# A change to a kernel

A Trainium2 kernel in raw Bass. Each change is traced through the code before it is run; then its result is given, and at the end why.

## The inputs

The reference program's inputs, by name, type and shape:

~~~text
x: float32 [4, 256, 256]
ctx_2048: float32 [4, 256, 256]
mask_Bx1xS2_ff0: float32 [4, 1, 256]
mask_BxSxS2_ff0: float32 [4, 256, 256]
L0_attn_Wq: float32 [256, 3072]
L0_attn_Wkv_a: float32 [256, 128]
L0_attn_kv_norm_w: float32 [64]
L0_attn_Wkv_b: float32 [64, 4096]
L0_attn_Wo: float32 [2048, 256]
L0_ffn_W: float32 [256, 256]
L0_ffn_gate_w: float32 [8, 256]
L0_ffn_A: float32 [8, 16, 256]
L0_ffn_B: float32 [8, 256, 16]
L1_attn_Wq: float32 [256, 2048]
L1_attn_Wk: float32 [256, 128]
L1_attn_Wv: float32 [256, 128]
L1_attn_Wo: float32 [2048, 256]
L1_xattn_Wq: float32 [256, 256]
L1_xattn_bq: float32 [256]
L1_xattn_Wkv: float32 [256, 512]
L1_xattn_bkv: float32 [512]
L1_xattn_Wp: float32 [256, 256]
L1_xattn_bp: float32 [256]
L1_ffn_lut: float32 [16]
L1_ffn_gate_idx: int32 [688, 256]
L1_ffn_up_idx: int32 [688, 256]
L1_ffn_down_idx: int32 [256, 688]
L2_attn_pre_norm_w: float32 [256]
L2_attn_w_a: float32 [256, 256]
L2_attn_w_i: float32 [256, 256]
L2_attn_w_v: float32 [256, 256]
L2_attn_out_proj_w: float32 [256, 256]
L2_attn_decay_bias: float32 [256]
L2_attn_ffn_norm_w: float32 [256]
L2_attn_w_gate_up: float32 [256, 2048]
L2_attn_w_down: float32 [1024, 256]
L2_xattn_w: float32 [256]
L2_xattn_u: float32 [256]
L2_ffn_gate_w: float32 [1024, 256]
L2_ffn_gate_b: float32 [1024]
L2_ffn_val_w: float32 [1024, 256]
L2_ffn_val_b: float32 [1024]
L2_ffn_out_w: float32 [256, 1024]
L2_ffn_out_b: float32 [256]
L3_attn_w_qkv: float32 [256, 768]
L3_attn_b_qkv: float32 [768]
L3_attn_w_out: float32 [256, 256]
L3_attn_b_out: float32 [256]
L3_xattn_wq: float32 [256, 256]
L3_xattn_bq: float32 [256]
L3_xattn_wk: float32 [256, 256]
L3_xattn_bk: float32 [256]
L3_xattn_wv: float32 [256, 256]
L3_xattn_bv: float32 [256]
L3_xattn_wo: float32 [256, 256]
L3_xattn_bo: float32 [256]
L3_ffn_W1: float32 [7, 256, 256]
L3_ffn_Wg: float32 [7, 256, 256]
L3_ffn_W2: float32 [7, 256, 256]
L3_ffn_Ws1: float32 [256, 256]
L3_ffn_Wsg: float32 [256, 256]
L3_ffn_Ws2: float32 [256, 256]
L3_ffn_gate_w: float32 [256, 7]
L3_ffn_gate_b: float32 [7]
L3_ffn_biases: float32 [7]
~~~

## The kernel

This version passes the check below. Parts that the changes do not touch are left out, as marked.

~~~python
import math
import numpy as np
import concourse.bass as bass
from concourse import mybir
from concourse.alu_op_type import AluOpType as ALU
ACT = mybir.ActivationFunctionType
AX = mybir.AxisListType
F32 = mybir.dt.float32
BF16 = mybir.dt.bfloat16
F16 = mybir.dt.float16
I16 = mybir.dt.int16
U8 = mybir.dt.uint8
I32 = mybir.dt.int32
U32 = mybir.dt.uint32
P = 128
NB, S, D = 4, 256, 256
TB = S // P
NT = NB * TB
CB = TB * D
KH = D // P
H = 16
LN_EPS = 1e-5
MAGIC = 12582912.0
# ... lines 24 to 30 left out
INTER = 688
LUT = 16
NJ1 = -(-INTER // P)
# ... lines 34 to 38 left out
HG, GROUPS = 4, H // 4
UNITS = GROUPS * NB * 2
MEET = "meet"
class Signal:
    def __init__(self, nc, name, step=1):
        self.sem, self.step, self.n, self.at = nc.alloc_semaphore(name), step, 0, {}
    def up(self, *key):
        self.n += self.step
        if key:
            self.at[key] = self.n
        return self.sem, self.step
    def all(self, *key):
        self.at[key] = self.n
    def now(self):
        return self.sem, self.n
def emit(programs, meet):
    asked = {p: next(p) for p in programs}
    while asked:
        moved = False
        for p in list(asked):
            while p in asked and asked[p] is not MEET and tuple(asked[p][1:]) in asked[p][0].at:
                signal, *key = asked[p]
                moved = True
                try:
                    asked[p] = p.send((signal.sem, signal.at[tuple(key)]))
                except StopIteration:
                    del asked[p]
        if asked and all(x is MEET for x in asked.values()):
# ... lines 67 to 83 left out
    for out, src in moves:
# ... lines 85 to 99 left out
def build(nc, d, out):
    t, v, a, g, sp = nc.tensor, nc.vector, nc.scalar, nc.gpsimd, nc.sync
    everyone = [mybir.EngineType.Pool, mybir.EngineType.Activation, mybir.EngineType.PE,
                mybir.EngineType.DVE, mybir.EngineType.SP]
    def signal(name, step=1):
        return Signal(nc, name, step)
    pair = [nc.alloc_psum_tensor(f"banks{i}{i + 1}", [P, 1024], F32) for i in (0, 2, 4)]
    rest_ = [nc.alloc_psum_tensor(f"bank{i}", [P, 512], F32) for i in range(6, 8)]
    banks = [Bank(x[:, c * 512:(c + 1) * 512]) for x in pair for c in range(2)] + [Bank(x) for x in rest_]
# ... lines 109 to 119 left out
    ones = sb("ones", P)
    iota8 = sb("iota8", 8)
    xt = sb("normed_t", KH * NB * S)
    tiny = sb("tiny", 256)
    stat = sb("stat", 6 * NT)
    small = sb("small", 64)
    big_a = sb("big_a", 4096)
# ... lines 127 to 137 left out
    W = {}
    def views(n):
        ar = Cut(arena_a if n in (0, 3, 6, 9, 11) else arena_b)
        if n == 0:
            W["wkva"], W["knw"], W["rope_c"], W["rope_s"] = ar.take(KH * 128), ar.take(LORA), ar.take(TB * HR), ar.take(TB * HR)
            W["wq0"], W["wfo"], W["tri"], W["otb0"] = ar.take(KH * H * 128), ar.take(8 * D), ar.take(P, BF16), ar.take(1024)
            tmp = Cut(arena_b)
# ... lines 145 to 187 left out
    x_in = [signal(f"token_load{b}", 16) for b in range(NB)]
    id_in, ctx_t_in, ctx_in = signal("identity_load", 16), signal("context_t_load", 16), signal("context_load", 16)
    rope_in = signal("rope_weight_load", 16)
    fold_q_in = [signal(f"query_fold_load{gg}", 16) for gg in range(GROUPS)]
    fold_o_in = [signal(f"output_fold_load{gg}", 16) for gg in range(GROUPS)]
# ... lines 193 to 199 stand in the diff
        if n == 0:
            sp.dma_start(W["wkva"], d["L0_wkva"]).then_inc(*up())
            sp.dma_start(W["knw"], rows("L0_attn_kv_norm_w", LORA)).then_inc(*up())
# ... lines 203 to 259 left out
    def load_last(n):
        up = loaded[11].up
# ... lines 262 to 265 left out
        if n == NE3 + 1:
            sp.dma_start(W["gw11"], d["L3f_gate"]).then_inc(*up())
            sp.dma_start(W["gb11"], rows("L3_ffn_gate_b", NE3)).then_inc(*up())
# ... lines 269 to 277 stand in the diff
    added = signal("residual_added")
    def xt_of(s, b):
        return (xt_a if b % 2 else xt_v, s, b)
    def lhs(x_t, i, k):
        return x_t[:, k * NB * S + i * P:k * NB * S + (i + 1) * P]
    AHEAD = dict(zip(("l0a", "l0x", "l0f", "l1a", "l1x", "l1f", "l2a", "l2x", "l2f", "l3a", "l3x", "l3f"),
                     ("setup", "l0a", "l0x", "l0f", "l1a", "l1x", "l1f", "l2a", "l2x", "l2f", "l3a", "l3x")))
    nm = tiny[:, 0:8]
    def rsqrt_gpsimd(dst, src, factor, more):
        g.tensor_scalar(dst, src, factor, more, ALU.mult, ALU.add).then_inc(*gs.up())
        g.wait_ge(*gs.now())
        return g.tensor_tensor(dst, dst, halves[:, 0:dst.shape[1]], ALU.pow)
    def norm_gpsimd(s, batches=range(NB)):
        for b in batches:
            c = slice(b * TB, (b + 1) * TB)
            mean, var = (mv.rearrange("p (t k) -> p k t", k=2)[:, k, c] for k in range(2))
            g.wait_ge(*(yield vs, AHEAD[s], "statistics", b))
            rsqrt_gpsimd(rs[:, c], var, 1.0, LN_EPS).then_inc(*gs.up(s, "rstd", b))
            g.tensor_scalar(nm[:, c], mean, -1.0, 0.0, ALU.mult, ALU.add).then_inc(*gs.up())
            g.wait_ge(*gs.now())
            g.tensor_tensor(nm[:, c], nm[:, c], rs[:, c], ALU.mult).then_inc(*gs.up(s, "scale", b))
    def copied_t(b, src, half=False):
# ... lines 300 to 304 left out
    def turned_scalar(s, b, bank_of):
        a.wait_ge(*(yield turned, s, b))
        a.copy(*copied_t(b, banks[bank_of(b)].f)).then_inc(*xt_a.up(s, b))
    def norm_vector(s, nf, bank_of=None, batches=range(NB)):
# ... lines 309 to 315 left out
    def norm_scalar(s, nf, bank_of=None, batches=range(NB), both=False):
        for b in batches:
            a.wait_ge(*(yield gs, s, "scale", b))
            for i in range(2 * b + (not both), 2 * b + 2):
                ins = a.activation(nf[:, i * D:(i + 1) * D], x[:, i * D:(i + 1) * D], ACT.Identity,
                                   scale=rs[:, i:i + 1], bias=nm[:, i:i + 1])
            ins.then_inc(*normed_a.up(s, b))
            if bank_of and b % 2:
                yield from turned_scalar(s, b, bank_of)
# ... lines 325 to 327 left out
    def norm_tensor(s, nf, bank_of, batches=range(NB), by_scalar=False):
        for b in batches:
# ... lines 330 to 332 left out
            if b >= 2:
                t.wait_ge(*(yield (xt_a, s, b - 2) if by_scalar else xt_of(s, b - 2)))
# ... lines 335 to 339 left out
    def high(b):
# ... lines 341 to 347 left out
    def finish(s, b, y):
        v.tensor_tensor(x_of(b), y, x_of(b), ALU.add).then_inc(*added.up(s, b))
        v.wait_ge(*added.now())
# ... lines 351 to 385 left out
    def some(steps, n):
        for _ in range(n):
            answer = None
            while True:
                try:
                    asks = steps.send(answer)
                except StopIteration:
                    return
                if asks is None:
                    break
                answer = yield asks
    q_made, q_lora, q_turns, q_rope = signal("q_projected"), signal("q_lora_copied"), signal("q_turning"), signal("q_rotated")
    q_in_psum, q_t_v, q_t_a = signal("q_turned"), signal("q_t_by_vector"), signal("q_t_by_scalar")
    scored, neg_max, exped = signal("scores"), signal("negated_maxima"), signal("exponentials")
# ... lines 400 to 425 left out
    def probability_turns_tensor(A, n):
        for hh in range(2):
            t.wait_ge(*(yield exped, A.s, n, hh))
# ... lines 429 to 431 left out
            turns(t, id_f, [(banks[4 + hh].f[:, z * P:(z + 1) * P], e[:, A.ko[i] + j * P:A.ko[i] + (j + 1) * P])
                            for z, (i, j) in enumerate(A.blocks)]).then_inc(*p_in_psum.up(A.s, n, hh))
# ... lines 434 to 450 left out
    def maxima_vector(A, n):
        for hh in range(2):
            m = A.mx[n % 2][:, 2 * hh:2 * hh + 2]
            v.wait_ge(*(yield scored, A.s, n, hh))
            if n >= 2:
                v.wait_ge(*(yield exped, A.s, n - 2, 1))
            if A.causal:
                for i in range(TB):
                    v.tensor_reduce(m[:, i:i + 1], score_bank(n, hh)[:, A.ko[i]:A.ko[i] + A.kw[i]], AX.X, ALU.max).then_inc(*vs.up())
            else:
                v.tensor_reduce(m, score_bank(n, hh).rearrange("p (t k) -> p t k", t=TB), AX.X, ALU.max).then_inc(*vs.up())
            v.wait_ge(*vs.now())
            v.tensor_scalar(m, m, -A.scale, None, ALU.mult).then_inc(*neg_max.up(A.s, n, hh))
    def exponentials_scalar(A, n, src_of=score_bank):
        k = n % 2
        for hh in range(2):
            e, src = A.eb[(2 * n + hh) % len(A.eb)], src_of(n, hh)
# ... lines 468 to 470 left out
            if n >= 2:
                a.wait_ge(*(yield vs, A.s, "sums", n - 2))
# ... lines 473 to 476 left out
            ins.then_inc(*exped.up(A.s, n, hh))
    shared = signal("shares")
    def sums_vector(A, n):
        v.wait_ge(*(yield exped, A.s, n, 1))
        if n >= 2:
            v.wait_ge(*(yield shared, A.s, n - 2, 1))
        v.reciprocal(A.rl[n % 2], A.ls[n % 2]).then_inc(*vs.up(A.s, "sums", n))
    def shares_gpsimd(A, n):
        g.wait_ge(*(yield vs, A.s, "sums", n))
# ... lines 486 to 491 left out
    def share_turns_tensor(A, n):
        for hh in range(2):
# ... lines 494 to 497 left out
            turns(t, id_f, [(banks[4 + hh].f[:, z * P:(z + 1) * P], e[:, A.ko[i] + j * P:A.ko[i] + (j + 1) * P])
                            for z, (i, j) in enumerate(A.blocks)]).then_inc(*p_in_psum.up(A.s, n, hh))
# ... lines 500 to 507 left out
    def heads_vector(A, n, dst, src):
# ... lines 509 to 511 left out
        v.tensor_copy(dst, src).then_inc(*o_t_v.up(A.s, n))
# ... lines 513 to 533 left out
    def l0_attention():
# ... lines 535 to 543 left out
        nf = big_a[:, 0:NB * CB]
# ... lines 545 to 662 left out
        def vector():
# ... lines 664 to 710 left out
            back = lut_vector(chunks)
# ... lines 712 to 804 left out
        def gpsimd():
# ... lines 806 to 819 left out
            back = lut_gpsimd(chunks)
# ... lines 821 to 879 left out
    def l0_cross():
        s = "l0x"
        nf = big_a[:, 0:NB * CB]
# ... lines 883 to 888 left out
        def tensor():
            yield from cross_values_tensor(s, [0])
            t.wait_ge(*(yield vs, s, "largest"))
            turns(t, id_f, [(top[0:1, 0:P], largest)]).then_inc(*ts.up(s, "largest turned"))
            t.wait_ge(*(yield vs, s, "largest of all"))
            t.matmul(top[:, P:P + 1], ones[0:1, :], top_of_all, start=True, stop=True).then_inc(*ts.up(s, "largest everywhere"))
            yield from cross_values_tensor(s, range(1, 2 * KH))
            t.wait_ge(*(yield loaded[1], "all"))
            t.wait_ge(*(yield vs, s, "row"))
            for b in range(NB):
                t.wait_ge(*(yield as_, s, "v", b))
                t.matmul(banks[4 + b].f.rearrange("p (t c) -> p t c", t=TB), row,
                         W["bias1"][0:1, b * D:(b + 1) * D].rearrange("p (o c) -> p o c", o=1).broadcast_to([1, TB, D]), start=True, stop=False)
                t.wait_ge(*(yield vs, s, "fp8", b))
                token_turns(banks[b].h, xq[:, b * CB:(b + 1) * CB], id_b).then_inc(*turned.up(s, b))
                t.wait_ge(*(yield xt_a, s, b))
                for i in range(TB):
                    ins = products(t, banks[4 + b].f[:, i * D:(i + 1) * D],
                                   [(lhs(xqt, b * TB + i, k), cq[:, b * CB + k * D:b * CB + (k + 1) * D]) for k in range(KH)], start=False, stop=i == TB - 1)
                ins.then_inc(*ts.up(s, b))
# ... lines 909 to 950 left out
        def scalar():
            yield from norm_scalar(s, l0x_nf, None, [3])
            yield from cross_values_scalar(s)
            for b in range(NB):
                a.wait_ge(*(yield turned, s, b))
                a.copy(xqt.rearrange("p (k c) -> p k c", k=KH)[:, :, b * S:(b + 1) * S],
                       banks[b].h[:, 0:KH * S].rearrange("p (k c) -> p k c", k=KH)).then_inc(*xt_a.up(s, b))
            yield from norm_scalar("l0f", nf, None, [0, 1])
            yield from turned_scalar("l0f", 1, low)
            yield from norm_scalar("l0f", nf, None, [2, 3])
            yield from turned_scalar("l0f", 3, low)
# ... lines 962 to 1031 left out
    def l0_ffn():
# ... lines 1033 to 1037 left out
        G_ = Gates(w, lg, E0, 2)
        nf = big_a[:, 0:NB * CB]
# ... lines 1040 to 1080 left out
        def vector():
            for b in range(NB):
                v.wait_ge(*(yield ts, s, "low", b))
                v.tensor_copy(lg[:, b * 16:(b + 1) * 16].rearrange("p (t c) -> p t c", t=TB), hb[b][:, :, P:]).then_inc(*vs.up())
            yield from some(gates_vector(G_, s), 4)
            v.tensor_scalar(G_.wm, G_.wm, LORA_ALPHA, None, ALU.mult).then_inc(*vs.up())
            v.wait_ge(*vs.now())
            for b in range(NB + 1):
                if b >= 2:
                    yield from norm_vector("l1a", nf, None, [b - 2])
                if b < NB:
                    if b >= 2:
                        v.wait_ge(*(yield ts, s, "turned", b - 2))
                    for i in range(TB):
                        ins = v.tensor_tensor(hw[b % 2][:, i * P:(i + 1) * P].rearrange("p (e r) -> p e r", e=E0),
                                              hb[b][:, i, 0:P].rearrange("p (e r) -> p e r", e=E0),
                                              bcast(G_.wm[:, (b * TB + i) * 8:(b * TB + i + 1) * 8].rearrange("p (e o) -> p e o", o=1), R0), ALU.mult)
                    ins.then_inc(*vs.up(s, "weighed", b))
                if b:
                    v.wait_ge(*(yield ts, s, "out", b - 1))
                    finish(s, b - 1, banks[6 + (b - 1) % 2].f)
                if b in (2, 4):
                    yield from turned_vector("l1a", b - 2, by_batch)
            yield MEET
        def scalar():
            yield from gates_scalar(G_, s)
            for b in range(2):
                yield from cross_keys_scalar(s, b)
            for b in range(NB + 1):
                if b < NB:
                    a.wait_ge(*(yield ts, s, "turned", b))
                    if b >= 2:
                        a.wait_ge(*(yield ts, s, "out", b - 2))
                    a.copy(hwt[b % 2], banks[b % 2].f[:, 0:TB * P]).then_inc(*as_.up(s, "hwt", b))
                if b >= 2:
                    yield from norm_scalar("l1a", nf, None, [b - 2])
                if b in (2, 3):
                    yield from cross_keys_scalar(s, b)
                if b == 3:
                    yield from turned_scalar("l1a", 1, by_batch)
            yield MEET
# ... lines 1122 to 1140 left out
    def whole_keys_vector():
        for b in range(NB):
            k_, s1, r1, ki = W["k4"][:, b * CB:(b + 1) * CB], key_scale[b][:, 0:32], key_scale[b][:, 32:64], key_whole[b % 2]
            v.tensor_reduce(s1, heads(k_), AX.X, ALU.max, apply_absolute_value=True).then_inc(*vs.up())
# ... lines 1145 to 1148 left out
            v.reciprocal(r1, s1).then_inc(*vs.up())
# ... lines 1150 to 1159 left out
            if b % 2:
                k = b // 2
                v.tensor_reduce(sv[:, k:k + 1], W["vtf"][:, k * 1024:(k + 1) * 1024], AX.X, ALU.max, apply_absolute_value=True).then_inc(*vs.up())
# ... lines 1163 to 1166 left out
        v.reciprocal(rv, sv).then_inc(*vs.up(L1X, "value_scale"))
# ... lines 1168 to 1171 left out
    def l1_attention():
# ... lines 1173 to 1175 left out
        nf, c2 = big_a[:, 0:NB * CB], Cut(big_a, NB * CB)
# ... lines 1177 to 1186 left out
        def tensor():
# ... lines 1188 to 1202 left out
            for n in range(UNITS + 6):
# ... lines 1204 to 1233 left out
                if n in (33, 35, 37):
# ... lines 1235 to 1237 left out
                    t.wait_ge(*(yield normed_a, "l1x", b))
                    token_turns(bank.f, l1x_nf[:, b * CB:(b + 1) * CB], id_f).then_inc(*turned.up("l1x", b))
            yield MEET
        def vector():
            for b in range(NB):
                if b == 1:
                    yield from norm_vector(s, nf, None, [3])
                v.wait_ge(*(yield ts, s, "v", b))
                v.tensor_copy(vt[:, b * 256:(b + 1) * 256], banks[2 + b].f[:, 0:256]).then_inc(*vs.up())
            yield MEET
            back, keys = lut_vector(chunks), whole_keys_vector()
            for n in range(UNITS + 6):
                if 0 <= n - 2 < UNITS:
                    yield from sums_vector(A, n - 2)
                if 0 <= n - 4 < UNITS:
                    u = n - 4
                    yield from heads_vector(A, u, big_a[:, u // 2 % 2 * 1024 + u % 2 * 512:u // 2 % 2 * 1024 + u % 2 * 512 + 512], banks[6].f)
                if 0 <= n - 3 < UNITS:
                    yield from probability_turns_vector(A, n - 3)
                if 0 <= n - 1 < UNITS:
                    yield from maxima_vector(A, n - 1)
                if 0 <= n - 1 < UNITS:
                    yield from some(back, 2)
                if n >= 4:
                    yield from some(keys, 1)
                if 0 <= n - 6 and n % 2 == 0:
                    yield from heads_product_vector(A, (n - 6) // 2)
            yield MEET
        def scalar():
# ... lines 1267 to 1273 left out
            for n in range(UNITS + 7):
                if n in (32, 34, 36):
                    yield from norm_scalar("l1x", l1x_nf, None, [(n - 32) // 2], both=True)
                if n in (34, 36, 38):
                    b = (n - 34) // 2
                    a.wait_ge(*(yield turned, "l1x", b))
                    a.copy(*copied_t(b, A.bank01["xt", b].f)).then_inc(*xt_a.up("l1x", b))
# ... lines 1281 to 1294 left out
        def gpsimd():
            yield from norm_gpsimd(s, [3])
            yield MEET
            back = lut_gpsimd(chunks)
# ... lines 1299 to 1315 left out
    def l1_cross():
# ... lines 1317 to 1321 left out
        mx, ls, rl = wk.take(NT * H), wk.take(NT * H), [wk.take(H) for _ in range(2)]
        c = Cut(arena_a)
        kt = [c.take(NT * P, BF16) for _ in range(H // 2)]
        qt_ = [c.take(H // 2 * P, BF16) for _ in range(2)]
        ca = Cut(arena_a, c.at)
        nf = l1x_nf
# ... lines 1328 to 1334 left out
        vtf = W["vtf"]
        vq = vtf.bitcast(BF16)
        co = Cut(W["oc4"], value_cut.at)
# ... lines 1338 to 1343 stand in the diff
            return kx.rearrange("p (r i e s c) -> p i r e s c", r=H // 2, i=NT, e=2, s=4)[:, i]
        def query_slots(i):
            return qx.rearrange("p (i r e s c) -> p i r e s c", r=H // 2, i=NT, e=2, s=4)[:, i]
# ... lines 1347 to 1351 left out
        def at(n):
            return n // H, n % H
        def ended_at(n):
            return n // H if 0 <= n < N and n % H == H - 1 else None
# ... lines 1356 to 1364 left out
        def tensor():
            def queries(b):
                t.wait_ge(*(yield xt_a, s, b))
# ... lines 1368 to 1381 left out
            for n in range(N + 14):
                if n < N:
# ... lines 1384 to 1389 left out
                    if n >= 3:
                        t.wait_ge(*(yield exped, s, n - 3))
# ... lines 1392 to 1394 left out
                if 0 <= n - 7 < N:
# ... lines 1396 to 1398 left out
                    if h == 0 and i >= 2:
                        t.wait_ge(*(yield added, s, i - 2))
                    if h == 0 and i >= 3 and i % 2:
                        t.wait_ge(*(yield xt_a, "l1f", (i - 3) // 2))
# ... lines 1403 to 1407 left out
                if (i := ended_at(n - 12)) is not None:
                    t.wait_ge(*(yield o_t_a, s, i))
                    if i == 0:
                        t.wait_ge(*(yield as_, s, "weights"))
# ... lines 1412 to 1418 stand in the diff
                s1, r1 = sq[:, b * 32:(b + 1) * 32], key_scale[b][:, 32:64]
                v.wait_ge(*(yield ts, s, "q", b))
                v.tensor_reduce(s1, heads(banks[4 + b].f), AX.X, ALU.max, apply_absolute_value=True).then_inc(*vs.up())
# ... lines 1422 to 1424 left out
                v.reciprocal(r1, s1).then_inc(*vs.up())
# ... lines 1426 to 1449 left out
            for n in range(N + 14):
                if n < N:
                    z = n
                    v.wait_ge(*(yield scored, s, n))
                    v.tensor_reduce(mx[:, z:z + 1], wide[n % 3], AX.X, ALU.max).then_inc(*vs.up())
                    v.wait_ge(*vs.now())
                    v.tensor_scalar(mx[:, z:z + 1], mx[:, z:z + 1], nsq[:, z:z + 1], LN255, ALU.mult, ALU.add).then_inc(*neg_max.up(s, n))
                if (i := ended_at(n - 8)) is not None:
                    v.wait_ge(*(yield exped, s, n - 8))
                    v.reciprocal(rl[i % 2], ls[:, i * H:(i + 1) * H]).then_inc(*vs.up())
# ... lines 1460 to 1464 left out
                if (i := ended_at(n - 13)) is not None:
# ... lines 1466 to 1468 left out
                    v.tensor_tensor(x_i, out_bank(i)[:, 0:D], x_i, ALU.add).then_inc(*added.up(s, i))
                    v.wait_ge(*added.now())
                    v.bn_stats(stat[:, 6 * i:6 * i + 6], x_i).then_inc(*vs.up())
                    v.wait_ge(*vs.now())
# ... lines 1473 to 1479 stand in the diff
                    a.wait_ge(*(yield vs, s, "keys", b))
                if n == 1:
# ... lines 1482 to 1487 left out
            yield from norm_scalar(s, nf, None, [3], both=True)
# ... lines 1489 to 1491 left out
            yield from turned_scalar(s, 3, last_bank)
# ... lines 1493 to 1499 left out
            for k in range(KH):
                a.activation(wp[k], wp[k], ACT.Identity, scale=sv[:, k:k + 1]).then_inc(*as_.up(s, "weights"))
            yield MEET
            for n in range(N + 11):
                if (b := batch_ended_at(n - 17)) is not None:
                    a.wait_ge(*(yield q_t_d[b % 2], s, b))
                    yield from norm_scalar("l1f", big_a, None, [b], both=True)
                if (b := batch_ended_at(n - 20)) is not None:
                    yield from turned_scalar("l1f", b, odd_bank)
                if n < N:
# ... lines 1510 to 1512 left out
                    a.activation(eb[n % 6].bitcast(U8), wide[n % 3], ACT.Exp, bias=mx[:, n:n + 1], scale=sq[:, n:n + 1],
                                 accum_out=ls[:, n:n + 1]).then_inc(*exped.up(s, n))
                if (i := ended_at(n - 10)) is not None:
                    a.wait_ge(*(yield o_in_psum, s, i))
# ... lines 1517 to 1523 stand in the diff
                g.wait_ge(*(yield as_, s, "part", b, 1))
                for i in range(TB):
                    g.tensor_tensor(pairs(kr[b], i), pairs(kr[b], i), key_slots(b * TB + i)[:, :, :, 1, :], ALU.subtract).then_inc(*gs.up())
                gs.all(s, "rest", b)
            def spread(b):
                g.wait_ge(*(yield vs, s, "q", b))
                for i in range(TB):
                    g.tensor_scalar(query_slots(b * TB + i), pairs(qi[b], i).rearrange("p r e (o c) -> p r e o c", o=1).broadcast_to([P, H // 2, 2, 4, HD]),
# ... lines 1532 to 1541 left out
            for n in range(N):
# ... lines 1543 to 1546 left out
                                ALU.mult, ALU.add).then_inc(*gs.up(s, "whole", n))
                if n % H == 4:
                    x_i = x[:, n // H * D:(n // H + 1) * D]
# ... lines 1550 to 1556 stand in the diff
            sp.dma_start(kt[pr].rearrange("p (i c) -> p i c", i=NT), kx[:, pr * 1024:(pr + 1) * 1024], transpose=True).then_inc(*k_t_d[pr].up(s))
        def sync():
            sp.wait_ge(*(yield gs, s, "spread", 0))
# ... lines 1560 to 1565 left out
            for pr in range(3, H // 2):
                turn_keys(pr)
            for n in range(N):
                i, h = at(n)
                if h == 4 and i + 1 < NT:
                    sp.wait_ge(*(yield gs, s, "spread", (i + 1) // TB))
                    if i:
                        sp.wait_ge(*(yield scored, s, i * H - 1))
                    turn_queries(i + 1)
                sp.wait_ge(*(yield exped, s, n))
# ... lines 1576 to 1582 stand in the diff
    h_in_psum, h_t_v, h_t_a = signal("hidden_turned"), signal("hidden_t_by_vector"), signal("hidden_t_by_scalar")
    down_made = signal("down_products")
    class Gated:
        def __init__(self, s, per, groups, gates, ups, pieces, hid, down, batch, turned, emptied, pair=None):
            self.pair = pair or (lambda q: (2 * (q % 3), [(gated_, s, q - 3)] if q >= 3 else []))
# ... lines 1588 to 1595 left out
    def gated_tensor(F, between):
        for q in range(F.n + 1):
            if q < F.n:
# ... lines 1599 to 1602 left out
                pair, free = F.pair(q)
# ... lines 1604 to 1611 left out
            if q and q % F.per == 0:
                g = q // F.per - 1
                t.wait_ge(*(yield gated_, F.s, q - 1))
# ... lines 1615 to 1621 left out
    def gated_vector(F, evacuate, between, soon=False):
# ... lines 1623 to 1627 left out
        for q in range(F.n + 2):
            if soon:
                yield from evacuated(q)
            if q < F.n:
                pair = F.pair(q)[0]
# ... lines 1633 to 1637 left out
                ins.then_inc(*gated_.up(F.s, q))
# ... lines 1639 to 1641 left out
    def gated_scalar(F, between):
        for q in range(F.n + 2):
            if q < F.n:
# ... lines 1645 to 1648 left out
                for cols, src, dst in F.pieces(q):
                    ins = a.activation(F.hidden(q)[dst, cols], banks[F.pair(q)[0]].f[src, cols], ACT.Silu)
                ins.then_inc(*silued.up(F.s, q))
            yield from between(q)
# ... lines 1653 to 1682 stand in the diff
    def rec_gpsimd(b):
        c = slice(b * TB, (b + 1) * TB)
        yield from norm_gpsimd(REC, [b])
# ... lines 1686 to 1689 left out
        rsqrt_gpsimd(rec_r[:, c], rec_var[:, c], 1.0, 1e-6).then_inc(*gs.up(REC, "r", b))
    def rec_scaled_vector(part, b, r, weight):
# ... lines 1692 to 1694 left out
        ins.then_inc(*vs.up(REC, part, b))
    def rec_vector(b):
        v.wait_ge(*(yield gs, REC, "r", b))
        v.wait_ge(*(yield normed_v, REC, b))
        v.wait_ge(*(yield normed_a, REC, b))
# ... lines 1700 to 1703 left out
    def rec_turn_scalar(part, b):
        a.wait_ge(*(yield turned, REC, part, b))
        a.copy(*copied_t(b, rec_bank(part, b).f)).then_inc(*xt_a.up(REC, part, b))
    def rec_turn_tensor(part, b, empty=None):
        t.wait_ge(*(yield vs, REC, part, b))
        if empty:
            t.wait_ge(*(yield empty))
        token_turns(rec_bank(part, b).f, rec_hn[:, b * CB:(b + 1) * CB], id_f).then_inc(*turned.up(REC, part, b))
    ALL = slice(0, P)
    BOTH = [(slice(0, 2 * S), ALL, ALL)]
    def l1_ffn():
# ... lines 1715 to 1717 left out
        nf = big_a[:, 0:NB * CB]
        TAIL = 64
        FULL = INTER - TAIL
        blocks = [slice(j * P, min(FULL, (j + 1) * P)) for j in range(NJ1 - 1)]
# ... lines 1722 to 1729 left out
            return [weight(INTER + TAIL, r) for r in blocks[q % 3 * 2:q % 3 * 2 + 2]]
        def pieces(q):
            return BOTH if q % 3 < 2 else [(slice(0, S), slice(0, last), slice(0, last)), (slice(S, 2 * S), slice(0, TAIL), upper)]
# ... lines 1733 to 1746 stand in the diff
            def evacuate(b):
                finish(s, b, banks[6 + b % 2].f)
                yield from ()
            back = ternary_vector()
            def ternary(q):
                if q in (5, 8, 11):
                    yield from norm_vector(REC, rec_nf, None, [q // 3 - 1])
# ... lines 1754 to 1760 stand in the diff
            def later(q):
                if q in (5, 8, 11):
# ... lines 1763 to 1783 stand in the diff
        states = big_b[:, 0:NB * KH * S]
        c = Cut(arena_b)
        buf = [[c.take(512), c.take(512), c.take(512), c.take(512), big_b[:, 2048 + 512 * i:2560 + 512 * i]] for i in range(NB)]
        mask01, junk = work[:, 2048:2560], work[:, 2560:2560 + D]
        ndb = tiny[:, 250:252]
        ssq, r2 = tiny[:, 56:64], tiny[:, 64:72]
        CLIP = -math.log(1e-10)
        SMALL = 2.0 ** -20
        unscaled = tiny[:, 72:73]
# ... lines 1793 to 1795 left out
        def weights(at, q):
            return [lambda k, j=2 * (q % NI) + c: W["wgu6"][:, k * 2 * FFN2 + at + j * P:k * 2 * FFN2 + at + (j + 1) * P] for c in range(2)]
        F = Gated(s, NI, NB, lambda q: weights(0, q), lambda q: weights(FFN2, q), lambda q: BOTH,
# ... lines 1799 to 1807 left out
        def tensor():
            def later(q):
                if q < 2:
                    yield from rec_turn_tensor("ffn", 2 + q)
                if q == 1:
                    t.wait_ge(*(yield xt_a, s, "ffn", 1))
# ... lines 1814 to 1817 left out
                if q == 16:
                    t.wait_ge(*(yield gated_, s, 13))
                    yield from wkv_turned_tensor(1)
            t.wait_ge(*(yield loaded[6], "all"))
            for pair in PAIRS:
                for b in pair:
                    t.wait_ge(*(yield xt_a, s, "rec", b))
                    projected(0, b, banks[a_bank[b]])
                if pair == PAIRS[0]:
                    yield from rec_turn_tensor("rec", 3, (xt_a, s, "rec", 1))
# ... lines 1828 to 1848 left out
        def vector():
# ... lines 1850 to 1856 left out
            def exponents(b):
                _, i_, u_, t_, cl = buf[b]
                v.wait_ge(*(yield as_, s, "ln", b))
                v.tensor_tensor_scan(cl, mask01, t_, 0.0, ALU.mult, ALU.add).then_inc(*vs.up(s, "sums", b))
# ... lines 1861 to 1919 left out
            v.wait_ge(*(yield turned, s, "rec", NB - 1))
# ... lines 1921 to 1932 left out
        def scalar():
# ... lines 1934 to 1944 left out
            for n in range(len(PAIRS) + 1):
# ... lines 1946 to 1958 left out
                if n:
                    for b in PAIRS[n - 1]:
                        z, _, u_, _, cl = buf[b]
                        a.wait_ge(*(yield vs, s, "sums", b))
# ... lines 1963 to 2160 left out
        nf = wkv_nf
        def tensor():
            yield from norm_tensor(s, nf, high, [3])
            yield from wkv_turned_tensor(2)
            yield from bias_turns_tensor()
            for b in range(2):
                yield from whole_turned_tensor(b)
            yield from wkv_turned_tensor(3)
            yield from whole_turned_tensor(2)
            yield MEET
        def vector():
            yield from norm_vector(s, nf, None, [3])
            yield from wkv_finish(1)
            yield from wkv_quotients(2)
            yield from wkv_maxima(3)
            yield from wkv_finish(2)
            yield from wkv_first_sums(3)
            yield from wkv_sums(3)
            yield from whole_vector(0, 2)
            yield from wkv_quotients(3)
            yield from whole_vector(2, 3)
            yield from wkv_finish(3)
            yield MEET
        def scalar():
            yield from norm_scalar(s, nf, None, [3])
            yield from turned_scalar(s, 3, high)
            for b in range(2):
                yield from norm_scalar("l2f", nf, None, [b], both=True)
            yield from wkv_weights_scalar(3)
            yield from wkv_inverse_scalar(3)
            yield from bias_turns_scalar()
            yield from norm_scalar("l2f", nf, None, [2], both=True)
            for b in range(3):
                yield from whole_turned_scalar(b)
            yield MEET
# ... lines 2196 to 2206 left out
    def quantise(dst, src, inv, tmp, hi=127.0):
# ... lines 2208 to 2210 left out
    def integers_vector(s, dst, src, dq, iv, scale, tmps, tiles=range(NT)):
# ... lines 2212 to 2247 left out
        nf = big_a[:, 0:NB * CB]
# ... lines 2249 to 2411 left out
    def parts_vector(N, m, n):
# ... lines 2413 to 2416 left out
        for i in range(TB):
            src = cur[:, i, 64:128].rearrange("p (h o c) -> p h o c", h=HG, o=1)
            ins = v.tensor_copy(k5[:, i, :, ks[0]:ks[-1] + 1:3, :], src.broadcast_to([P, HG, len(ks), HD]))
        ins.then_inc(*part_v.up(N.A.s, m, n))
    def parts_scalar(N, m, n):
# ... lines 2422 to 2425 left out
        for i in range(TB):
            src = cur[:, i, 0:64].rearrange("p (h o c) -> p h o c", h=HG, o=1)
# ... lines 2428 to 2473 left out
    def cross_weights_vector(n):
        s1, r1 = tiny[:, 32 + 4 * n:34 + 4 * n], tiny[:, 34 + 4 * n:36 + 4 * n]
        src = W["wqo10"][:, n * 512:(n + 1) * 512]
# ... lines 2477 to 2491 left out
        bank, empty = A.next_bank(("w", n), (as_, CROSS, "weights", n))
# ... lines 2493 to 2499 left out
        bank = A.bank01["w", n]
# ... lines 2501 to 2518 left out
        bank, empty = cross_a.next_bank(("xq", b), (xt_a, CROSS, b))
# ... lines 2520 to 2530 left out
        bank, empty = cross_a.next_bank(("q", m), (vs, CROSS, "values", m))
# ... lines 2532 to 2572 left out
        nf = big_a[:, 0:NB * CB]
# ... lines 2574 to 2659 left out
        def tensor():
            t.wait_ge(*(yield loaded[9], "all"))
            for n in range(LAST):
                if 0 <= n - 4 < UNITS:
                    yield from narrow_scores_tensor(N, n - 4, exped, (fill_l, fill_r))
                if 0 <= n - 8 < UNITS:
                    yield from heads_tensor_of_pair(n - 8)
                if n < UNITS and n % 2 == 0:
                    yield from qkv_tensor(n // 2)
                if batch_at(n) is not None:
                    yield from out_tensor(batch_at(n))
                if n == 1:
                    yield from norm_tensor(s, nf, heads_bank, [3], by_scalar=True)
                if n - 2 in WEIGHTS:
                    yield from cross_weights_tensor(A, WEIGHTS.index(n - 2))
                if 0 <= n - 6 < UNITS:
                    yield from share_turns_tensor(A, n - 6)
                if n == 33:
                    yield from cross_turned_tensor(0)
                if n in (35, 37):
                    yield from cross_project_tensor((n - 35) // 2)
            yield MEET
# ... lines 2682 to 2781 left out
    def l3_cross():
        s, so = "l3x", "l3x_out"
        nf = big_a[:, 0:NB * CB]
# ... lines 2785 to 2798 left out
        items_tensor, items_vector, items_scalar, ffn_gpsimd, ffn_sync = l3_ffn()
        ALL_ITEMS = 4 * NB * NE3
# ... lines 2801 to 2829 left out
        def output_divided(b, i):
# ... lines 2831 to 2845 left out
            v.reciprocal(oiv[:, n:n + 1], odq[:, n:n + 1]).then_inc(*vs.up(so, "scale", b, i))
        def output_integers(b, i):
            n = b * TB + i
            g.wait_ge(*(yield vs, so, "scale", b, i))
            g.tensor_scalar(oc[i], oc[i], oiv[:, n:n + 1], MAGIC, ALU.mult, ALU.add).then_inc(*gs.up())
            g.wait_ge(*gs.now())
            g.tensor_scalar(xq[:, n * D:(n + 1) * D], oc[i], MAGIC, 127.0, ALU.subtract, ALU.min).then_inc(*gs.up(so, "integers", b, i))
# ... lines 2853 to 2857 left out
        def integers_copied(b):
# ... lines 2859 to 2861 left out
            a.copy(xot[b % 2], A.bank01["x", b].h[:, 0:KH * S]).then_inc(*xt_a.up(so, b))
        def out_tensor(b):
            bank, empty = A.next_bank(("y", b), (vs, so, "y", b))
            t.wait_ge(*(yield empty))
            t.wait_ge(*(yield xt_a, so, b))
# ... lines 2867 to 2881 left out
        def added_maxima(u):
            b = u // 8
            for hh in range(2):
                m, e = A.mx[u % 2][:, 2 * hh:2 * hh + 2], A.eb[(2 * u + hh) % 4]
                v.wait_ge(*(yield scored, s, u, hh))
                if u >= 2:
                    v.wait_ge(*(yield p_in_psum, s, u - 2, hh))
                    v.wait_ge(*(yield exped, s, u - 2, 1))
# ... lines 2890 to 2895 left out
        def exponentials(u):
            for hh in range(2):
# ... lines 2898 to 2902 left out
                ins.then_inc(*exped.up(s, u, hh))
        def tensor():
            for n in range(FIRST, LAST):
# ... lines 2906 to 2922 left out
                if (b := output_at(n, 27)) is not None and b < NB - 1:
# ... lines 2924 to 2926 left out
                    token_turns(bank.f, big_a[:, b * CB:(b + 1) * CB], id_f).then_inc(*turned.up("l3f", b))
# ... lines 2928 to 2930 left out
        def vector():
            for n in range(FIRST, LAST):
                if 0 <= n - 6 < UNITS:
                    yield from probability_turns_vector(A, n - 6)
                for i in range(TB):
                    if (b := output_at(n, 18, i)) is not None:
                        yield from output_divided(b, i)
                if (b := output_at(n, 24)) is not None:
                    yield from out_vector(b)
                if 0 <= n - 4 < UNITS:
                    yield from added_maxima(n - 4)
                if FIRST < n <= UNITS and n % 2 == 0:
                    yield from parts_vector(N, n // 2 - 1, 2)
                if n == 9:
                    yield from cross_integers_vector(3, nf)
                if n < UNITS and n % 2 == 0:
                    yield from cross_project_vector(n // 2)
                    yield from parts_vector(N, n // 2, 0)
                if n < UNITS and n % 2:
                    yield from parts_vector(N, n // 2, 1)
                if n in (43, 45, 47):
                    yield from some(items_vector, 1)
            yield from some(items_vector, ALL_ITEMS)
        def scalar():
            yield from norm_scalar(s, nf, None, [3], both=True)
            for n in range(FIRST, LAST):
# ... lines 2957 to 2962 left out
                if (b := output_at(n, 28)) is not None and b < NB - 1:
                    a.wait_ge(*(yield turned, "l3f", b))
                    a.copy(*copied_t(b, A.bank01["xt", b].f)).then_inc(*xt_a.up("l3f", b))
# ... lines 2966 to 3005 left out
    def l3_ffn():
# ... lines 3007 to 3009 left out
        G_ = Gates(w, lg, NE3, TOP3, W["bi11"])
        nf = big_a[:, 0:NB * CB]
# ... lines 3012 to 3016 left out
        def weights(at, q):
# ... lines 3018 to 3023 left out
        def pair(q):
            if q < 2:
                return 2 + 2 * q, [(masked, "l3x", UNITS - 1, 1), (p_t_v, "l3x", UNITS - 1), (p_t_a, "l3x", UNITS - 1)]
            if q < 6:
                return 2 + 2 * (q % 2), [(gated_, s, q - 2)]
            return 2 * (q % 3), [(gated_, s, q - 3)] if q > 6 else [(xt_a, s, 3), (vs, s, "logits_read")]
        F = Gated(s, 1, len(order), lambda q: weights(0, q), lambda q: weights(D, q), lambda q: BOTH, [big_b[:, i * 512:(i + 1) * 512] for i in range(4)],
                  lambda g: [(ALL, W["w11b"][:, expert(g) * 512 + k * D:expert(g) * 512 + (k + 1) * D]) for k in range(KH)],
                  lambda g: order[g][0], lambda b: (xt_a, s, b), emptied, pair)
        def tensor():
            def later(q):
                if q == 3:
                    t.wait_ge(*(yield vs, "l3x_out", "y", 3))
                    t.wait_ge(*(yield normed_a, s, 3))
                    token_turns(banks[0].f, nf[:, 3 * CB:4 * CB], id_f).then_inc(*turned.up(s, 3))
                if q == 4:
                    t.wait_ge(*(yield xt_a, s, 3))
                    for i in range(NT):
                        ins = products(t, lb[:, i, 0:NE3], [(lhs(xt, i, k), W["gw11"][:, k * NE3:(k + 1) * NE3]) for k in range(KH)])
                    ins.then_inc(*ts.up(s, "logits"))
                yield None
            t.wait_ge(*(yield loaded[11], "all"))
            yield from gated_tensor(F, later)
        def vector():
            back = gates_vector(G_, s)
# ... lines 3049 to 3055 left out
            def evacuate(g):
                b, e = order[g]
                y = banks[6 + g % 2].f
                if e == NE3:
                    if g:
                        v.wait_ge(*(yield added, s, g - 1))
                    v.tensor_tensor(x_of(b), y, x_of(b), ALU.add).then_inc(*added.up(s, g))
                else:
                    v.wait_ge(*(yield added, s, g - 1))
# ... lines 3065 to 3067 left out
                    ins.then_inc(*added.up(s, g))
# ... lines 3069 to 3077 left out
        def scalar():
            def between(q):
                if q == 3:
                    a.wait_ge(*(yield turned, s, 3))
                    a.copy(*copied_t(3, banks[0].f)).then_inc(*xt_a.up(s, 3))
                if q == 4:
                    yield from gates_scalar(G_, s)
                yield None
            yield from gated_scalar(F, between)
        def gpsimd():
            yield from norm_gpsimd(s, [3])
        def sync():
            for b in range(NB):
# ... lines 3091 to 3097 stand in the diff
        g.memset(halves, -0.5).then_inc(*gs.up())
        g.memset(ones, 1.0).then_inc(*gs.up("setup", "ones"))
        g.memset(W["tri"], 0.0).then_inc(*gs.up())
# ... lines 3101 to 3169 left out
    down, up = i["L1_ffn_down_idx"].T, i["L1_ffn_up_idx"].T
# ... lines 3171 to 3212 left out
~~~

## The check

Each version is built for the chip and then run in the instruction-level simulator with its race detector on. The run must end, and the outputs must be finite and agree with the reference within bounds. A version can fail by a data race, a semaphore race, a deadlock, NaN or inf, wrong values, a read of memory that it has not written, or a refusal by the build. The simulator fills memory that was never written with NaN and refuses most reads of bytes that still belong to an earlier tile.

## Change 1, to the kernel above

~~~diff
--- before.py
+++ after.py
@@ -193,7 +193,7 @@
     lut_v_in = signal("lut_value_load", 16)
     chunk_in = [signal(f"lut_chunk_load{i}", 16) for i in range(2)]
     loaded = {n: signal(f"stage{n}_loads", 16) for n in (0, 1, 2, 3, 4, 6, 7, 8, 9, 10, 11)}
-    ternary_in = signal("ternary_weight_loads", 16)
+    ternary_in = [signal(f"ternary_weight_loads{i}", 16) for i in range(2)]
     stored = signal("store", 16)
     def load(n):
         up = loaded[n].up if n in loaded else None
@@ -269,9 +269,8 @@
             sp.dma_start(W["bi11"], rows("L3_ffn_biases", NE3)).then_inc(*up())
             loaded[11].all("all")
     def load_ternary():
-        sp.dma_start(W["wg8"], d["L2f_gv"]).then_inc(*ternary_in.up())
-        sp.dma_start(W["wo8"], d["L2f_o"]).then_inc(*ternary_in.up())
-        ternary_in.all("all")
+        sp.dma_start(W["wg8"], d["L2f_gv"]).then_inc(*ternary_in[0].up("all"))
+        sp.dma_start(W["wo8"], d["L2f_o"]).then_inc(*ternary_in[1].up("all"))
     ts, vs, as_, gs = signal("tensor_steps"), signal("vector_steps"), signal("scalar_steps"), signal("gpsimd_steps")
     normed_v, normed_a = signal("normed_by_vector"), signal("normed_by_scalar")
     turned, xt_v, xt_a = signal("normed_turned"), signal("normed_t_by_vector"), signal("normed_t_by_scalar")
@@ -1338,6 +1337,8 @@
         oc, ot = [co.take(D) for _ in range(2)], [co.take(D) for _ in range(2)]
         wp = [W["wp4"][:, j * D:(j + 1) * D] for j in range(KH)]
         N = H * NT
+        items_tensor, items_vector, items_scalar, ffn_gpsimd, ffn_sync = l1_ffn()
+        ALL_ITEMS = 2 * NB * NJ1
         def pairs(r, i):
             return r[:, i * D:(i + 1) * D].rearrange("p (r e c) -> p r e c", r=H // 2, e=2)
         def key_slots(i):
@@ -1412,7 +1413,9 @@
                     products(t, out_bank(i)[:, 0:D], [(ot[i % 2][:, j * P:(j + 1) * P], wp[j]) for j in range(KH)]).then_inc(*out_made.up(s, i))
                 if (b := batch_ended_at(n - 19)) is not None:
                     yield from norm_tensor("l1f", big_a, odd_bank, [b], by_scalar=True)
-            yield MEET
+                if n in (128, 132):
+                    yield from some(items_tensor, 1)
+            yield from some(items_tensor, ALL_ITEMS)
         def vector():
             def whole_queries(b):
                 f = HD ** -0.5
@@ -1473,7 +1476,9 @@
                     v.bn_aggr(mv[:, 2 * i:2 * i + 2], stat[:, 6 * i:6 * i + 6]).then_inc(*vs.up())
                     if i % TB:
                         vs.all(s, "statistics", i // TB)
-            yield MEET
+                if n in (131, 134):
+                    yield from some(items_vector, 1)
+            yield from some(items_vector, ALL_ITEMS)
         def scalar():
             def part(b, n):
                 if n == 0:
@@ -1517,7 +1522,10 @@
                     if i >= 2:
                         a.wait_ge(*(yield out_made, s, i - 2))
                     a.copy(ot[i % 2], out_bank(i)[:, D:2 * D]).then_inc(*o_t_a.up(s, i))
-            yield MEET
+                if n in (130, 133):
+                    yield from some(items_scalar, 1)
+            yield from norm_scalar("l1f", big_a, None, [3], both=True)
+            yield from some(items_scalar, ALL_ITEMS)
         def gpsimd():
             yield from norm_gpsimd(s, [3])
             def second_rest(b):
@@ -1550,7 +1558,7 @@
                     g.tensor_tensor(x_i, x_i, W["bp4"], ALU.add).then_inc(*gs.up(s, "bias", n // H))
                 if (b := batch_ended_at(n - 8)) is not None:
                     yield from norm_gpsimd("l1f", [b])
-            yield MEET
+            yield from ffn_gpsimd()
         def turn_queries(i):
             sp.dma_start(qt_[i % 2].rearrange("p (r q) -> p r q", r=H // 2), qx[:, i * 1024:(i + 1) * 1024], transpose=True).then_inc(*q_t_d[i % 2].up(s, i))
         def turn_keys(pr):
@@ -1576,7 +1584,8 @@
                 if n >= 6:
                     sp.wait_ge(*(yield gs, s, "whole", n - 6))
                 sp.dma_start(p8[n % 6].rearrange("p (j q) -> p j q", j=NT // 2), eb[n % 6], transpose=True).then_inc(*p_t_d[n % 6].up(s, n))
-            yield MEET
+            sp.wait_ge(*(yield added, s, NT - 1))
+            yield from ffn_sync()
         return tensor, vector, scalar, gpsimd, sync
     hid_gate, hid_up = signal("gates_projected"), signal("ups_projected")
     silued, gated_ = signal("gates_silued"), signal("hidden_gated")
@@ -1653,30 +1662,32 @@
     def nothing(q):
         yield from ()
     TERNARY = "l2f"
-    gam = tiny[:, 100:106]
+    gam, gam_sums = tiny[:, 100:106], tiny[:, 124:127]
+    ternary_sums = banks[3].f[:, S:S + 3]
     def ternary_vector():
         tmp = work[:, 2048:4096]
-        v.wait_ge(*(yield ternary_in, "all"))
-        for n, src in enumerate((W["wg8"][:, 0:2048], W["wg8"][:, 2048:4096], W["wo8"])):
-            gm, dst = gam[:, 2 * n:2 * n + 2], W["tn8"][n]
-            v.tensor_reduce(gm[:, 0:1], src, AX.X, ALU.add, apply_absolute_value=True).then_inc(*vs.up(TERNARY, "sums", n))
+        sources = (W["wg8"][:, 0:2048], W["wg8"][:, 2048:4096], W["wo8"])
+        for n, src in enumerate(sources):
+            v.wait_ge(*(yield ternary_in[n // 2], "all"))
+            v.tensor_reduce(gam_sums[:, n:n + 1], src, AX.X, ALU.add, apply_absolute_value=True).then_inc(*vs.up(TERNARY, "sums", n))
             yield None
-            v.wait_ge(*(yield gs, TERNARY, "mean", n))
-            v.tensor_scalar(gm[:, 0:1], gm[:, 0:1], 1.0 / (P * 2048), 1e-5, ALU.mult, ALU.max).then_inc(*vs.up())
+        v.wait_ge(*(yield ts, TERNARY, "sums"))
+        v.tensor_scalar(gam[:, 0::2], ternary_sums, 1.0 / (P * 2048), 1e-5, ALU.mult, ALU.max).then_inc(*vs.up(TERNARY, "means"))
+        v.wait_ge(*vs.now())
+        v.reciprocal(gam[:, 1::2], gam[:, 0::2]).then_inc(*vs.up())
+        for n, src in enumerate(sources):
             v.wait_ge(*vs.now())
-            v.reciprocal(gm[:, 1:2], gm[:, 0:1]).then_inc(*vs.up())
-            v.wait_ge(*vs.now())
-            v.tensor_scalar(tmp, src, gm[:, 1:2], MAGIC, ALU.mult, ALU.add).then_inc(*vs.up())
+            v.tensor_scalar(tmp, src, gam[:, 2 * n + 1:2 * n + 2], MAGIC, ALU.mult, ALU.add).then_inc(*vs.up())
             yield None
             v.wait_ge(*vs.now())
             v.tensor_scalar(tmp, tmp, MAGIC, 1.0, ALU.subtract, ALU.min).then_inc(*vs.up())
             yield None
             v.wait_ge(*vs.now())
-            v.tensor_scalar(dst, tmp, -1.0, None, ALU.max).then_inc(*vs.up(TERNARY, "weights", n))
+            v.tensor_scalar(W["tn8"][n], tmp, -1.0, None, ALU.max).then_inc(*vs.up(TERNARY, "weights", n))
             yield None
-    def ternary_gpsimd(n):
-        g.wait_ge(*(yield vs, TERNARY, "sums", n))
-        g.partition_all_reduce(gam[:, 2 * n:2 * n + 1], gam[:, 2 * n:2 * n + 1], P, bass.bass_isa.ReduceOp.add).then_inc(*gs.up(TERNARY, "mean", n))
+    def ternary_tensor():
+        t.wait_ge(*(yield vs, TERNARY, "sums", 2))
+        t.matmul(ternary_sums, ones, gam_sums, start=True, stop=True).then_inc(*ts.up(TERNARY, "sums"))
     REC = "l2a"
     rec_nf, rec_hn = big_a[:, 0:NB * CB], big_a[:, NB * CB:]
     rec_var, rec_r = tiny[:, 32:40], tiny[:, 40:48]
@@ -1733,14 +1744,19 @@
         def down(g):
             return [(slice(0, r.stop - r.start), wd[0:r.stop - r.start, j * D:(j + 1) * D]) for j, r in enumerate(blocks)] + \
                    [(upper, wd[upper, (NJ1 - 1) * D:])]
+        def pair(q):
+            return 2 * ((q + 2) % 3), ([(gated_, s, q - 3)] + [(vs, TERNARY, "means")] * (q == 8) if q >= 3 else [(exped, "l1x", H * NT - 3 + q)])
         F = Gated(s, NJ1 // 2, NB, gates, ups, pieces, [big_b[:, i * NJ1 * S:(i + 1) * NJ1 * S] for i in range(2)], down, lambda g: g,
-                  lambda b: (xt_a, s, b), lambda g: (xt_a, REC, "rec", g - 2) if g >= 2 else (xt_a, s, g + 2))
+                  lambda b: (xt_a, s, b), lambda g: (xt_a, REC, "rec", g - 2) if g >= 2 else (xt_a, s, 3) if g else (added, "l1x", NT - 2), pair)
         def tensor():
             def later(q):
-                if q == 0:
+                if q == 3:
                     yield from norm_tensor(s, nf, high, [3], by_scalar=True)
+                if q == 5:
+                    yield from ternary_tensor()
                 if q in (6, 9, 12):
                     yield from rec_turn_tensor("rec", q // 3 - 2)
+                yield None
             yield from gated_tensor(F, later)
             yield MEET
         def vector():
@@ -1754,7 +1770,9 @@
                 if q in (6, 9, 12):
                     yield from rec_vector(q // 3 - 2)
                 if q >= 3:
-                    yield from some(back, 2 if q % 3 == 2 else 1)
+                    yield from some(back, (2, 1, 1, 2, 2, 1, 2, 1, 0, 0, 0)[q - 3])
+                if q < 2:
+                    yield None
             yield from gated_vector(F, evacuate, ternary)
             yield MEET
         def scalar():
@@ -1763,21 +1781,21 @@
                     yield from norm_scalar(REC, rec_nf, None, [q // 3 - 1])
                 if q in (7, 10, 13):
                     yield from rec_turn_scalar("rec", q // 3 - 2)
-            yield from norm_scalar(s, nf, None, [3], both=True)
-            yield from turned_scalar(s, 3, high)
+                if q == 3:
+                    yield from turned_scalar(s, 3, high)
+                yield None
             yield from gated_scalar(F, later)
             yield MEET
         def gpsimd():
             yield from norm_gpsimd(s, [3])
             for n in range(3):
-                yield from ternary_gpsimd(n)
                 yield from rec_gpsimd(n)
             yield MEET
         def sync():
             load_ternary()
             load(6)
             yield MEET
-        return tensor, vector, scalar, gpsimd, sync
+        return tensor(), vector(), scalar(), gpsimd, sync
     def l2_attention():
         s = "l2a"
         nf = rec_nf
@@ -3091,7 +3109,7 @@
                 sp.wait_ge(*(yield added, s, order.index((b, NE3 - 1))))
                 sp.dma_start(out[b].rearrange("(t p) f -> p t f", p=P), x_of(b).rearrange("p (t f) -> p t f", t=TB)).then_inc(*stored.up())
         return tensor(), vector(), scalar(), gpsimd, sync
-    STAGES = [l0_attention, l0_cross, l0_ffn, l1_attention, l1_cross, l1_ffn,
+    STAGES = [l0_attention, l0_cross, l0_ffn, l1_attention, l1_cross,
               l2_attention, l2_cross, l2_ffn, l3_attention, l3_cross]
     stages = [f() for f in STAGES]
     def setup_gpsimd():
~~~

### Trace

1. Hunks in order.
 - `ternary_in` becomes two semaphores, one per load (`wg8`, `wo8`).
 - `load_ternary` increments each by 16 under "all".
 - `l1_cross` calls `l1_ffn()`; `ALL_ITEMS = 2 * NB * NJ1` = 48.
 - Tensor, vector and scalar of `l1_cross` lose their MEET and take FFN items at n = 128/132, 131/134, 130/133, then the rest. Scalar also gets `norm_scalar("l1f", big_a, None, [3], both=True)`.
 - gpsimd goes on into `ffn_gpsimd()`; sync waits `added` NT-1 and runs `ffn_sync()`.
 - Ternary means move from `partition_all_reduce` to a matmul into `banks[3].f[:, S:S + 3]`; new `gam_sums` is `tiny[:, 124:127]`.
 - `pair(q)`, new `emptied`, and `later` shifted to q == 3 (norm) and q == 5 (`ternary_tensor`).
 - Counts for `some(back, ...)`; `l1_ffn` leaves STAGES.

2. Two load semaphores. Source n waits `ternary_in[n // 2]`: n = 0 and 1 read `wg8`, index 0; n = 2 reads `wo8`, index 1. Each semaphore has a single DMA and reaches 16. This closes.

3. Score banks with the MEET gone. N = H*NT = 128. `pair(q)` gives 2*((q+2)%3): q=0 gives 4, q=1 gives 0, q=2 gives 2. The waits are `exped` for 125, 126 and 127. The exponentials read `wide[n % 3]`: 125%3 = 2, 126%3 = 0, 127%3 = 1, which are pairs 4, 0 and 2. Each pair is therefore waited on through its last reader. For q >= 3 the wait is `gated_` q-3, whose pair is the same. This closes.

4. Banks 6 and 7. Down product g=0 goes to bank 6 and waits `(added, "l1x", NT - 2)`, tile 6. Bank 7 gets the batch 3 turn at q == 3, before down g=1, which waits `xt_a` s 3. Does that turn come after tile 7 is read? The batch 3 norm needs `gs` "scale" 3, which needs `vs` "statistics" 3, which vector raises after `added` 7. That chain orders it. The bodies of `high` and `out_bank` are left out, but the waits fit banks 6 and 7.

5. Batch 3 norm into big_a columns 1536 to 2047. The `qx` slices of 1024 bf16 per tile suggest tile 3 sits there; its placement is in left-out lines. Batches 0 to 2 wait `q_t_d`; batch 3 has no such wait. By then scalar has passed all of `exped`, and tile 3's queries fed scores 48 to 63, far earlier on the same scalar queue. Nothing in the printed lines breaks this.

6. Sync. `added` NT-1 is raised after the last output product, so the loads of `wg8`, `wo8` and stage 6 come after the work of the cross stage that leads to that sum. `gpsimd` runs `norm_gpsimd(s, [3])` first in both versions. This closes as far as the printed lines go.

7. New matmul's operands. `ones` is [128, 128] of 1.0 in SBUF, `gam_sums` is [128, 3], and the output is [128, 3] in PSUM, one bank, fp32. Each output row is the sum over all partitions. `gam_sums` is written by three reduces; PE waits on "sums" 2, the last on one vector semaphore. The strides `gam[:, 0::2]` and `gam[:, 1::2]` give three means and three reciprocals. The operands are legal.

8. Who else owns bank 3, columns 256 to 258? F.n = 12 (NB groups of NJ1//2 = 3). `pair(q)` is 2 for q = 2, 5, 8, 11. `gated_scalar` reads gates from `banks[F.pair(q)[0]]` over columns 0 to 511, so gates fill bank 2 and the ups fall in bank 3, the other half of the pair. For q = 5, q%3 is 2, and `pieces` names column ranges 0:256 and 256:512, the second being the 64-wide tail. So the tail's ups of q = 5 lie in bank 3, columns 256 to 511, over the same columns as `ternary_sums`. The output covers all 128 partitions, so whichever half the tail occupies is hit.

9. Where is the matmul issued? `gated_tensor` loops `for q in range(F.n + 1)` and opens with `if q < F.n`, the products; `later` must run at q = 12 too, so `between(q)` stands outside that block, after it. Hence at q = 5 PE issues the gates and ups of q = 5 into banks 2 and 3, then `ternary_tensor`. Its only wait is `t.wait_ge(*(yield vs, TERNARY, "sums", 2))`.

10. Does that wait come after vector has read the ups of q = 5? Vector runs `gated_` q first and `ternary(q)` after it. The counts (2, 1, 1, ...) start at q = 3. At q = 3, two steps: sums 0 and sums 1. At q = 4, one step: sums 2. At q = 5, `gated_` 5 first, then one step that waits `ts` "sums". So "sums" 2 is raised between `gated_` 4 and `gated_` 5, and says nothing of `gated_` 5.

11. Could another wait order them? `pair(5)` waits `gated_` 2 and the down of g = 0 waits `gated_` 2; the down of g = 1, at q = 6, waits `gated_` 5 but is issued after the matmul. `pair(8)` waits on "means", which protects the sums against the next user of the pair but not the ups of q = 5 against the sums. PE is free to write columns 256 to 258 as soon as "sums" 2 is up, while vector has still to run the product that reads them. No increment links the two.

12. What each order does. If PE is first, three token columns of the tail hold absolute-weight sums instead of ups. If vector overlaps, PE writes and vector reads the same bank and quadrants; the Trainium skill's PSUM page says that raises PSUM_COLLISION. The accesses are unordered in either case, and the detector sees the same bytes.

13. Hang check, briefly. Vector at q = 5 waits on `ts` "sums", which PE raises after the products of q = 5 (needing `gated_` 2) and "sums" 2 (raised at q = 4). No cycle. The `yield None` steps match `some` with one item per trip.

14. Weighing: the handover of banks from the cross stage holds. The fault is the PE write into bank 3 against vector's read of the ups at q = 5, unordered on every schedule. Wrong values would follow only where PE goes first. The forecast is a data race on that bank.

Verdict before the run: it fails with a data race (chance of passing: 12 in 100).

### Result

The version failed with a data race.

~~~text
PsumBankConflict: PSUM bank conflict (core 0): DVE READ(banks23) and the earlier PE WRITE(banks23) both use PSUM bank 3, partitions 0-31, and nothing orders them: the earlier instruction is PE instruction #3305 and engine DVE is only synchronized with PE instructions through #3304.
Prior Instruction I-11286 :  PE Matmult wait:S[vector_steps]>=736 out=[dt.float32@banks23_set+768:[[1024, 128], [1, 3]]] in=[dt.float32@tiny_set+124:[[256, 128], [1, 3]], dt.float32@ones_set:[[128, 128], [1, 128]]] start_tensor_calc=True stop_tensor_calc=True tile_size=(128, 128) tile_position=(0, 0)  update:S[tensor_steps]++1
Current Instruction I-11269 : DVE TensorTensor wait:S[ups_projected]>=6 out=[dt.float32@big_b_set+2560:[[4096, 112], [1, 256]]] in=[dt.float32@big_b_set+2560:[[4096, 112], [1, 256]], dt.float32@banks23_set+512:[[1024, 112], [1, 256]]] op=AluOpType.mult 
~~~

## Trying a fix

Steps 8 to 11 found it: I-11286 is the `ternary_sums` matmul, waiting only `vector_steps` 736; I-11269 is the first `q == 5` product, over 112 partitions of bank 3. PE must wait for `gated_` 5 before that matmul, which also covers the tail product.

~~~diff
--- before.py
+++ after.py
@@ -1754,4 +1754,5 @@
                     yield from norm_tensor(s, nf, high, [3], by_scalar=True)
                 if q == 5:
+                    t.wait_ge(*(yield gated_, s, q))
                     yield from ternary_tensor()
                 if q in (6, 9, 12):
~~~

The increment of `gated_` 5 comes with vector's last product of that step, so both reads of bank 3 precede the matmul. Vector likely makes it before its wait for `ts` "sums", and its inputs are issued by PE before `later(5)`, so no cycle is expected. `pair(8)` still holds the next owner until "means". The remaining risk is an overlap in `tiny`, `work` or `big_b` that this fault hid. Chance of passing: 83 in 100.

The patched version passed the check.

The run confirms the cure: every product of q = 5 now precedes the sums matmul; the patched version was not run on a chip. In the forecast, "both reads of bank 3" is likely false: the printed slice of five `blocks` gives one up block at q = 5. PE gives up issuing the q = 6 products before `gated_` 5. An untested place is `q == 6`, after the down product's own `gated_` 5 wait.

## Why change 1 failed

The Trainium skill's PSUM page sets the rule: two engines are kept apart by bank and quadrant, not by address, so the sums need their own place in the bank's handover. Before the change `partition_all_reduce` kept them in `tiny`, and in the printed lines of `l1_ffn` bank 3 was touched only by the pair's own trips, each freed through `gated_`. A chip can be harmed: a TensorE write that meets a VectorE read there in time raises PSUM_COLLISION and can spoil the read.

The trace in hindsight. The forecast was right. Steps 10 and 11 decided it, with bank 3 from step 8. Step 8 is false in "the tail's ups of q = 5 lie in bank 3, columns 256 to 511": `blocks` has five entries, so the printed slice `blocks[q % 3 * 2:q % 3 * 2 + 2]`, by its offset the list of ups, gives one block at q = 5, in columns 0 to 255. Its "whichever half the tail occupies is hit" falls too. So step 12's "the detector sees the same bytes" is false too: the read covers offsets 512 to 767 of `banks23`, the write 768 to 770. Step 11's "the product that reads them" and the overwrite of step 12 fall with it. Step 14 is false in "only where PE goes first": disjoint columns leave the ups whole in that order, and by the PSUM page it is an overlapping read that returns wrong data. Step 9 inferred the matmul's place from left-out lines; #3304 and #3305 confirm it. Steps 4 to 6 rest partly on left-out lines; the pass of the patched version agrees with them without testing them alone.

To carry over. When a small result is placed in a spare-looking part of a rotating PSUM bank, find which trip owns that bank at the moment of the write, and check that a wait orders the write against the other engine's access to the same quadrants of that bank, even where the columns differ.
